# A change to a kernel

A Trainium2 kernel in raw Bass. Each change is traced through the code before it is run; then its result is given, and at the end why.

## The inputs

From the reference program:

~~~python
kernel_name = 'mk_adaln_d1_jaxref_r4_db5dc2'
_drawn_inputs = setup_inputs
def setup_inputs(seed: int=0):
    np.random.seed(seed)
    _w = jnp.asarray
    def _L0_attn_setup():
        import jax, jax.numpy as jnp
        import numpy as np
        NEG_INF = -1e+30
        key = jax.random.key(seed)
        k1, k2, k3 = jax.random.split(key, 3)
        B, S, D, H = (4, 512, 256, 16)
        dk = D // H
        x = jax.random.normal(k1, (B, S, D), dtype=jnp.float32)
        bound = 1.0 / np.sqrt(D)
        W_qkv = jax.random.uniform(k2, (3, H, dk, D), dtype=jnp.float32, minval=-bound, maxval=bound)
        W_o = jax.random.uniform(k3, (D, H * dk), dtype=jnp.float32, minval=-bound, maxval=bound)
        return {'x': x, 'W_qkv': W_qkv, 'W_o': W_o}
    _L0_attn_in = _L0_attn_setup()
    def _L0_ffn_setup():
        import jax, jax.numpy as jnp
        import numpy as np
        N_EMBD = 256
        EXPERT_SIZES = [(4, 256), (4, 512)]
        TOP_K = 2
        B, S = (1, 512)
        WIDTHS = []
        for count, size in EXPERT_SIZES:
            WIDTHS += [size] * count
        OFFSETS = np.concatenate([[0], np.cumsum(WIDTHS)]).astype(np.int64)
        E = len(WIDTHS)
        TOTAL_W = int(OFFSETS[-1])
        MAX_W = max(WIDTHS)
        def _stack_experts(w1, w2):
            W1e, W2e = ([], [])
            for e in range(E):
                off, wd = (int(OFFSETS[e]), WIDTHS[e])
                pad = MAX_W - wd
                W1e.append(jnp.pad(w1[:, off:off + wd], ((0, 0), (0, pad))))
                W2e.append(jnp.pad(w2[off:off + wd, :], ((0, pad), (0, 0))))
            return (jnp.stack(W1e), jnp.stack(W2e))
        key = jax.random.key(seed)
        k1, k2, k3, k4 = jax.random.split(key, 4)
        x = jax.random.normal(k1, (B, S, N_EMBD), jnp.float32)
        router_w = jax.random.normal(k2, (E, N_EMBD), jnp.float32) * 0.02
        w1 = jax.random.truncated_normal(k3, -3.0, 3.0, (N_EMBD, TOTAL_W), jnp.float32) * 0.02
        w2 = jax.random.truncated_normal(k4, -3.0, 3.0, (TOTAL_W, N_EMBD), jnp.float32) * 0.02
        return {'x': x, 'router_w': router_w, 'w1': w1, 'w2': w2}
    _L0_ffn_in = _L0_ffn_setup()
    _L0_c = _w((lambda *s: np.random.randn(*s).astype(np.float32) * 0.05)(4, 256))
    _L0_wmod = _w((lambda *s: np.random.randn(*s).astype(np.float32) * 0.05)(256, 6 * 256) * 256 ** (-0.5))
    _d = {'L0_attn_x': _L0_attn_in['x'], 'L0_attn_W_qkv': _L0_attn_in['W_qkv'], 'L0_attn_W_o': _L0_attn_in['W_o'], 'L0_ffn_router_w': _L0_ffn_in['router_w'], 'L0_ffn_w1': _L0_ffn_in['w1'], 'L0_ffn_w2': _L0_ffn_in['w2'], 'L0_c': _L0_c, 'L0_wmod': _L0_wmod}
    _x0 = _d['L0_attn_x']
    _d['L0_attn_x'] = jax.random.normal(jax.random.fold_in(jax.random.key(seed), 1), (4, 2048, 256), dtype=_x0.dtype)
    del _x0
    return _d
def setup_inputs(seed=0):
    import zlib
    import numpy as np
    out = dict(_drawn_inputs(seed))
    spreads = {}
    factors = {'L0_attn_W_qkv': 8.0,
     'L0_attn_W_o': 8.0,
     'L0_ffn_router_w': 7.796,
     'L0_ffn_w1': 7.461,
     'L0_ffn_w2': 6.823,
     'L0_c': 5.581,
     'L0_wmod': 5.455}
    for name, (base, spread) in spreads.items():
        noise = np.random.default_rng([zlib.crc32(name.encode()), seed]).standard_normal(out[name].shape)
        drawn = base * np.exp(spread * noise) if base else spread * noise
        out[name] = jnp.asarray(drawn.astype(out[name].dtype))
    for name, factor in factors.items():
        out[name] = (out[name] * factor).astype(out[name].dtype)
    return out
~~~

## The kernel

This version passes the check below. Parts that the changes do not touch are left out, as marked.

~~~python
from contextlib import ExitStack
from dataclasses import dataclass
from typing import Any
import concourse.bass as bass
from concourse import mybir
F32 = mybir.dt.float32
F32R = mybir.dt.float32r
BF16 = mybir.dt.bfloat16
I32 = mybir.dt.int32
ALU = mybir.AluOpType
ACT = mybir.ActivationFunctionType
AX = mybir.AxisListType
P = 128
B, S, D, H = 4, 2048, 256, 16
DK = D // H
T = B * S
KK = D // P
TB = 512
TT = TB // P
NBLK = T // TB
BPB = S // TB
# ... lines 22 to 24 left out
HG = 4
NG = B * H // HG
QT = S // P
PARTS = 3
STACK = 6 * DK
VW = 2 * DK
WIDTHS = [256] * 4 + [512] * 4
E = len(WIDTHS)
# ... lines 33 to 36 left out
UNITS = [(j, kt, max(0, kt - TT * j) * P) for j in range(BPB) for kt in range(TT * (j + 1))]
NU = len(UNITS)
# ... lines 39 to 63 left out
TURN = NU - 4
def chunk_plan():
    steps = [(n, k) for n in range(NU) for k in range(POINTS)]
# ... lines 67 to 70 left out
    span, total = sum(main_cost[n] for n, _ in early + late), sum(chunk_cost)
    ahead, share = 0, 0
    while share * span < total * sum(main_cost[n] for n, _ in late):
        share += chunk_cost[ahead]
        ahead += 1
    plan = [[] for _ in range(POINTS * NU)]
    for part, order in ((early, range(ahead, NC)), (late, range(ahead))):
        c, done, spent = order.start, 0, 0
        part_span, part_total = sum(main_cost[n] for n, _ in part), sum(chunk_cost[c] for c in order)
# ... lines 80 to 84 left out
                c += 1
        assert c == order.stop
    return ahead, plan
# ... lines 88 to 99 stand in the diff
    for g in range(NG):
# ... lines 101 to 118 stand in the diff
        def _(sp):
            for s in counts[0::4]:
                sp.sem_inc(s, FIRST)
# ... lines 122 to 139 left out
def adaln_layer(nc, x, wqkv_t, wo_t, rw_t, w1, w2, c_t, wmod, out):
    q_parts = nc.dram_tensor("q_parts", (D, PARTS, T), BF16, kind="Internal").ap()
    k_parts = nc.dram_tensor("k_parts", (D, PARTS, T), BF16, kind="Internal").ap()
    v_ones = nc.dram_tensor("v_ones", (T, H * VW), F32, kind="Internal").ap()
    contexts = nc.dram_tensor("contexts", (H * VW, T), F32, kind="Internal").ap()
    dens = nc.dram_tensor("dens", (NBLK, H, TB), F32, kind="Internal").ap()
    inverses = nc.dram_tensor("inverses", (NBLK, H, TB), F32, kind="Internal").ap()
    rows_out = nc.dram_tensor("rows_out", (E * CAP + TB, ROW), F32, kind="Internal").ap()
    acc = nc.dram_tensor("acc", (T + TB, D), F32, kind="Internal").ap()
    with ExitStack() as whole:
        def sb(name, shape, dt=F32, at=whole):
            return at.enter_context(nc.sbuf_tensor(name, shape, dt))
# ... lines 152 to 159 left out
        def bank(n, count=1):
# ... lines 161 to 169 left out
        keep = Keep(before=sb("before", [P, P]), ones=sb("ones_b", [P, P]), lower=sb("lower", [P, E, E]),
                    upto=sb("upto", [P, E, E]), token=sb("token", [P, T // P], I32), first_i=sb("first_i", [P, E], I32),
                    first=sb("first", [P, E]), used=sb("used", [P, E]), mod_rows=sb("mod_rows", [P, B, 2, D]),
                    gate_inv=sb("gate_inv", [P, B, D]), masks=sem("masks"))
# ... lines 174 to 178 left out
        attend(nc, sb, sem, bank, x, q_parts, k_parts, v_ones, contexts, dens, inverses, rows_out, acc,
# ... lines 180 to 184 left out
def block1(nc, sb_, sem, sems, counts, bank, x, wqkv_t, wo_t, rw_t, c_t, wmod, q_parts, k_parts, v_ones,
           wo_s, rw_s, ident, mod_t, gates, w_in):
    with ExitStack() as own:
        def sb(name, shape, dt=F32):
            return sb_(name, shape, dt, own)
# ... lines 190 to 218 left out
        rooted, inverted = sems("rooted"), sems("inverted")
# ... lines 220 to 225 left out
        with nc.Block() as block:
            @block.sync
            def _(sp):
# ... lines 229 to 246 left out
                for p in range(2):
                    sp.wait_ge(stored[p], FIRST + 16 * 5 * NBLK // 2)
# ... lines 249 to 267 left out
            def _(act):
# ... lines 269 to 276 left out
                nc.scalar.activation(wqkv_hi[:, :, :], wqkv_s[:, :, :], ACT.Copy).then_inc(wqkv_split, 1)
                act.wait_ge(ones_set, 2)
                def part_1(p, i, o):
# ... lines 280 to 282 left out
                    nc.scalar.activation(parts[p][:, o, 0, :], bank(2 + o), ACT.Copy).then_inc(part1[p], 1)
                def part_2(p, i, o):
                    act.wait_ge(rest1[p], FIRST + 4 * i + o + 1)
                    nc.scalar.activation(parts[p][:, o, 1, :], rest[:, o, :], ACT.Copy).then_inc(part2[p], 1)
                def values(p, i, half):
                    act.wait_ge(v_mm[p], FIRST + 2 * i + half + 1)
                    nc.scalar.activation(
                        vt[p][:, 2 * half:2 * half + 2, :, 0:DK],
                        bank(6 + half).rearrange("p (t h c) -> p t h c", t=2, h=H), ACT.Copy).then_inc(v_done[p], 1)
                def high_parts(p, i):
                    for k in range(KK):
                        act.wait_ge(ht_done[p], FIRST + KK * i + k + 1)
                        nc.scalar.activation(ht_hi[p][:, k, :], ht[p][:, k, :], ACT.Copy).then_inc(ht_high[p], 1)
# ... lines 296 to 325 left out
            def _(dve):
# ... lines 327 to 329 left out
                nc.vector.reciprocal(ce[:, :, :], ce[:, :, :]).then_inc(c_steps, 1)
# ... lines 331 to 365 left out
                def normalise(p, i):
                    dve.wait_ge(rooted[p], FIRST + i + 1)
                    nc.vector.reciprocal(rstd[p][:, :], rstd[p][:, :]).then_inc(inverted[p], 1)
                    dve.wait_ge(inverted[p], FIRST + i + 1)
# ... lines 370 to 500 left out
class Choice:
    def __init__(self, sb, name, places=1):
        self.gate_e = sb(f"gate_e_{name}", [P, TT, E])
# ... lines 504 to 547 left out
    def count(self, nc, tile, keep):
# ... lines 549 to 573 left out
def attend(nc, sb_, sem, bank, x, q_parts, k_parts, v_ones, contexts, dens, inverses, rows_out, acc,
           wo_s, rw_s, ident, mod_t, gates, w_in, keep, arena, w1, w2, w1_raw, w2_raw, raw_in, tiles):
    with ExitStack() as own:
        def sb(name, shape, dt=F32):
            return sb_(name, shape, dt, own)
        heads = arena[0:STACK + PARTS, :].bitcast(BF16)
        qs = heads[:, 0:HR * S].rearrange("p (r s) -> p r s", r=HR)
        qh = [qs[:, r, :] for r in range(HR)]
        kh = [heads[:, (HR + r) * S:(HR + r + 1) * S] for r in range(HR)]
        vs = [sb(f"vs{p}", [P, QT, HG, VW]) for p in range(2)]
        probs = [sb(f"probs{k}", [P, HG, TB]) for k in range(PB)]
# ... lines 585 to 588 left out
        maxima = [sb(f"maxima{p}", [P, HG, QT]) for p in range(2)]
        early = sb("early", [P, HG, QT, (S - 1) // CW])
        early_max = sb("early_max", [P, HG, QT])
        neg = [sb(f"neg{p}", [HG * QT, PARTS, P], BF16) for p in range(2)]
        neg_rest = sb("neg_rest", [HG * QT, P])
# ... lines 594 to 600 stand in the diff
        stats = sb("stats_b", [P, TT, 6])
        mv = sb("mv_b", [P, TT, 2])
        rstd = sb("rstd_b", [P, TT])
        choice = Choice(sb, "a")
# ... lines 605 to 617 left out
        heads_in = [sem(f"heads_in{r}") for r in range(HR)]
        v_in = [sem(f"v_in{p}") for p in range(2)]
        max_mm, max_done, max_all, max_t = sem("max_mm"), sem("max_done"), sem("max_all"), sem("max_t")
        neg_done, neg_in = sem("neg_done"), sem("neg_in")
        s_mm, exp_done, pv_mm, ctx_done = sem("s_mm"), sem("exp_done"), sem("pv_mm"), sem("ctx_done")
        ctx_stored = [sem(f"ctx_stored{k}") for k in range(2)]
        mod_mm, mod_steps = sem("modb_mm"), sem("modb_steps")
        sums_in, inverted, inverse_out = sem("sums_in"), sem("sums_inverted"), sem("inverse_out")
# ... lines 626 to 630 left out
        r_steps, count_mm, placed, used_done = sem("r_steps"), sem("count_mm"), sem("placed"), sem("used_done")
        over_done, over_out, sent = sem("over_done"), sem("over_out"), sem("sent")
        raw_zero, table_steps = sem("raw_zero"), sem("table_steps")
# ... lines 634 to 640 stand in the diff
        def slot_bank(kind, g, k):
            return bank(4 + SLOT[kind, g, k] % MS)
        with nc.Block() as block:
            def fetch(engine, n, done):
                cols = slice(n * TB, (n + 1) * TB)
                if n:
                    engine.wait_ge(h2_done, TT * n)
                    engine.wait_ge(over_out, 16 * n)
                else:
                    engine.wait_ge(mod_steps, 2 + B)
                for k in range(KK):
                    heads = slice(k * H // KK, (k + 1) * H // KK)
                    engine.dma_start(num[:, k, :], contexts[heads.start * VW:heads.stop * VW, cols].rearrange(
                        "(h c) t -> h c t", c=VW)[:, 0:DK, :]).then_inc(done, 16)
                    engine.dma_start(den[:, k, :], inverses[n][heads, :].unsqueeze(1).to_broadcast(
                        [H // KK, DK, TB])).then_inc(done, 16)
                engine.dma_start(xres[:, :, :], x[cols, :].rearrange("(t p) d -> p t d", p=P)
                                    ).then_inc(done, 16)
            @block.sync
            def _(sp):
                def load(a):
                    g, h = divmod(a, HG)
                    b, hg = divmod(g, NG // B)
                    if a >= HR:
                        sp.wait_ge(s_mm, NS * ((a - HR) // HG + 1))
                    rows = slice((hg * HG + h) * DK, (hg * HG + h + 1) * DK)
                    toks = slice(b * S, (b + 1) * S)
                    for side, src, same in ((qh[a % HR], q_parts, False), (kh[a % HR], k_parts, True)):
                        for r0, n, other in ((0, 3, 0), (3 * DK, 2, 1), (5 * DK, 1, 2)):
# ... lines 670 to 673 left out
                            sp.dma_start(side[r0:r0 + n * DK, :], s).then_inc(heads_in[a % HR], 16)
                def load_v(g):
                    b, hg = divmod(g, NG // B)
                    if g >= 2:
                        sp.wait_ge(pv_mm, NU * (g - 1))
                    src = v_ones[b * S:(b + 1) * S, hg * (HG * VW):(hg + 1) * (HG * VW)]
                    sp.dma_start(vs[g % 2][:, :, :, :].rearrange("p t h c -> p t (h c)"),
                                 src.rearrange("(t p) c -> p t c", p=P)).then_inc(v_in[g % 2], 16)
                def store(g, j):
                    b, hg = divmod(g, NG // B)
                    sp.wait_ge(ctx_done, BPB * g + j + 1)
                    sp.dma_start(contexts[hg * P:(hg + 1) * P, b * S + j * TB:b * S + (j + 1) * TB],
                                 ctx_out[j % 2][:, :]).then_inc(ctx_stored[j % 2], 16)
                    sp.dma_start(dens[b * BPB + j, hg * HG:(hg + 1) * HG, :],
# ... lines 688 to 709 stand in the diff
                    sp.wait_ge(s_mm, NS * NG)
                    sp.wait_ge(raw_zero, 2)
                    for k in range(KK):
# ... lines 713 to 719 left out
                for a in range(HG):
                    load(a)
                load_v(0)
                for a in range(HG, HR):
# ... lines 724 to 726 left out
                for g in range(NG):
                    for a in range(HG * g + HR - HG, HG * (g + 1) + HR - HG):
                        if HR <= a < HG * NG:
                            load(a)
                    if g:
# ... lines 732 to 739 stand in the diff
                            late_inverses(NBLK - BPB + j)
                            fetch(sp, NBLK - BPB + j, late_ctx_in)
                    if g + 1 < NG:
                        put_neg(g + 1)
                store(NG - 1, BPB - 1)
                late_inverses(NBLK - 1)
                fetch(sp, NBLK - 1, late_ctx_in)
                load_weights()
                for k in range(2):
                    sp.wait_ge(ctx_stored[k], 32 * NG * BPB // 2)
            @block.gpsimd
            def _(pool):
# ... lines 752 to 756 left out
                for r in range(HR):
                    pool.wait_ge(tables_set, 2 + r)
                    nc.gpsimd.memset(kh[r][STACK:STACK + PARTS, :], 1.0).then_inc(tables_set, 1)
                pool.wait_ge(tables_set, 2 + HR)
                nc.gpsimd.memset(row[:, :, :], 0.0).then_inc(tables_set, 1)
                nc.gpsimd.iota(empty_id[:, :], [[P, TT]], T, 1).then_inc(tables_set, 1)
                pool.wait_ge(tables_set, 4 + HR)
                nc.gpsimd.tensor_copy(row[:, :, D + E:D + E + 1].bitcast(I32), empty_id[:, :].unsqueeze(2)).then_inc(tables_set, 1)
                pool.wait_ge(tables_set, 5 + HR)
# ... lines 766 to 784 left out
                for i in range(FILLS):
                    if i >= 2:
                        pool.wait_ge(empty_out[i % 2], 16 * (i // 2) + 16 * TT * (1 - i % 2))
                    nc.gpsimd.dma_start(rows_out[i * TB:(i + 1) * TB, :].rearrange("(t p) c -> p t c", p=P),
# ... lines 789 to 805 stand in the diff
                                          keep.token[:, n * TT:(n + 1) * TT].unsqueeze(2)).then_inc(token_done, 1)
                def send(n):
# ... lines 808 to 810 left out
                    for t in range(TT):
                        for c in range(2):
                            nc.gpsimd.indirect_dma_start(
                                rows_out[:, :], bass.IndirectOffsetOnAxis(ap=choice.place[:, c, t:t + 1], axis=0),
                                row[:, t, :], None).then_inc(sent, 16)
                def store_over(n):
                    pool.wait_ge(over_done, n + 1)
# ... lines 818 to 825 stand in the diff
                    store_over(n)
                for n in LATE:
                    name_tokens(n)
                    store_over(n)
                    if n == NBLK - 1:
                        pool.wait_ge(s_mm, NS * NG)
# ... lines 832 to 834 left out
                pool.wait_ge(sent, 128 * NBLK)
                pool.wait_ge(over_out, 16 * NBLK)
            @block.scalar
            def _(act):
                def context(g, j):
                    act.wait_ge(pv_mm, NU * g + UNITS_TO[j])
                    if 2 * g + j // 2:
                        act.wait_ge(ctx_stored[j % 2], 32 * (2 * g + j // 2))
                    nc.scalar.activation(ctx_out[j % 2][:, :], bank(3), ACT.Copy).then_inc(ctx_done, 1)
                def root(n):
                    act.wait_ge(var_done, (2 * TT + 1) * (n + 1))
# ... lines 846 to 858 stand in the diff
                        if (u, h) == (u0 + 4, 2):
                            root(n)
                        for k in range(KK):
                            if (u, h) == (u0 + 6, 2 + k):
                                turned(n, k)
# ... lines 864 to 870 stand in the diff
                        for h in range(HG):
                            if h == 2 and u == LAG - 1 and g:
# ... lines 873 to 875 left out
                            at = HG * u + h
                            if g == NG - 1:
                                late(u, h)
                            elif n >= 0:
                                if at == SCORES_TO[DEVIATION] + 6:
                                    root(n)
                                for k in range(KK):
                                    if at == SCORES_TO[TRANSPOSE[k]] + 1:
                                        turned(n, k)
                                if at == SCORES_TO[ROUTE] + 1:
                                    router_exp(n)
                            s = NS * g + HG * u + h
# ... lines 888 to 890 left out
                context(NG - 1, BPB - 1)
                for u in range(NU, LATE[NBLK - 1] + 8):
                    for h in range(HG):
                        late(u, h)
            @block.vector
            def _(dve):
# ... lines 897 to 901 left out
                def chunk(g, c):
# ... lines 903 to 907 left out
                    tile = slot_bank("chunk", g, c)[:, 0:w]
# ... lines 909 to 915 left out
                def turn(g):
# ... lines 917 to 920 left out
                    dve.wait_ge(max_all, 2 * g + 1)
                    nc.vector.tensor_tensor(maxima[p][:, :, :], maxima[p][:, :, :], early_max[:, :, :], ALU.max
# ... lines 923 to 929 stand in the diff
                    nc.vector.scalar_tensor_tensor(out=neg_rest[:, :], in0=m, scalar=-1.0, in1=neg[p][:, 0, :],
                                                   op0=ALU.mult, op1=ALU.subtract).then_inc(neg_done, 1)
                    dve.wait_ge(neg_done, 4 * g + 2)
                    nc.vector.tensor_copy(neg[p][:, 1, :], neg_rest[:, :]).then_inc(neg_done, 1)
                    dve.wait_ge(neg_done, 4 * g + 3)
                    nc.vector.tensor_tensor(neg[p][:, 2, :], neg_rest[:, :], neg[p][:, 1, :], ALU.subtract
                                            ).then_inc(neg_done, 1)
                def widen():
                    for w in range(2):
                        nc.vector.tensor_copy(work[w][:, :].rearrange("p (k n) -> p k n", n=P),
                                              mod_t[:, 2 + w, :, :].rearrange("p k b -> p (k b)").unsqueeze(2).to_broadcast(
                                                  [P, KK * B, P])).then_inc(mod_steps, 1)
                def mod_row(b):
                    dve.wait_ge(mod_mm, b + 1)
                    nc.vector.tensor_copy(keep.mod_rows[:, b, :, :], slot_bank("mod", 1, b).rearrange(
                        "p (w d) -> p w d", w=2)).then_inc(mod_steps, 1)
                def gate_inverse(b):
                    nc.vector.reciprocal(keep.gate_inv[:, b, :], gates[:, b, D:2 * D]).then_inc(mod_steps, 1)
                def first_places():
                    dve.wait_ge(keep.masks, 10)
# ... lines 950 to 961 stand in the diff
                    else:
                        dve.wait_ge(late_ctx_in, 16 * (2 * KK + 1) * (n - EARLY_BLOCKS + 1))
                    nc.vector.tensor_tensor(num[:, :, :], num[:, :, :], den[:, :, :], ALU.mult).then_inc(ctx_norm, 1)
                def gate_attention(n, half):
                    dve.wait_ge(o_mm, 2 * n + half + 1)
# ... lines 967 to 973 stand in the diff
                    dve.wait_ge(gated_done, 2 * n + half + 1)
                    ts = slice(2 * half, 2 * half + 2)
# ... lines 976 to 996 left out
                def modulate(n):
                    dve.wait_ge(rooted, n + 1)
                    nc.vector.reciprocal(rstd[:, :], rstd[:, :]).then_inc(rstd_done, 1)
# ... lines 1000 to 1007 left out
                def over_gate(n):
                    if n == 0:
                        dve.wait_ge(mod_steps, 2 + 2 * B)
# ... lines 1011 to 1015 left out
                def count(n):
                    dve.wait_ge(count_mm, n + 1)
# ... lines 1018 to 1024 stand in the diff
                        gate_attention(n, half)
                    for half in range(2):
                        residual(n, half)
                    statistics(n)
                    deviation(n)
                    centre(n)
# ... lines 1031 to 1037 stand in the diff
                    choice.share(nc, dve, n, RS, r_steps, row)
                    count(n)
                def entry(step, ins):
# ... lines 1041 to 1047 stand in the diff
                                widen()
                            if c in MOD:
                                mod_row(MOD.index(c))
                            if c in GATE_INVERSE:
                                gate_inverse(GATE_INVERSE.index(c))
# ... lines 1053 to 1060 stand in the diff
                                gate_attention(n, PROJECT.index(c))
                            if c in RESIDUAL:
                                residual(n, RESIDUAL.index(c))
                            if c == STATISTICS:
                                statistics(n)
                            if c == DEVIATION:
                                deviation(n)
                            if c == CENTRE:
                                centre(n)
                            if c == MODULATE:
                                modulate(n)
                            if c == PROBABILITY:
                                dve.wait_ge(r_exp, n + 1)
                                choice.compare(nc, dve, n, RS, r_steps, keep)
                            if c == RANK:
                                choice.order(nc, dve, n, RS, r_steps, keep)
                            if c == SHARE:
                                choice.share(nc, dve, n, RS, r_steps, row)
                            if c == COUNT:
                                count(n)
                            if c == OVER:
# ... lines 1082 to 1087 stand in the diff
                dve.wait_ge(used_done, NBLK + 2)
                entry(1, nc.vector.tensor_tensor(need[:, :], keep.used[:, :], keep.first[:, :], ALU.subtract))
                entry(2, nc.vector.tensor_scalar(need[:, :], need[:, :], float(TB - 1), None, ALU.add))
                entry(3, nc.vector.tensor_copy(need_i[:, :], need[:, :]))
# ... lines 1092 to 1110 left out
            def _(pe):
                pe.wait_ge(tables_set, 2 + HR)
                pe.wait_ge(mask_set, 3)
                pe.wait_ge(w_in, 32)
                def take(kind, g, k):
                    slot = SLOT[kind, g, k]
                    if slot >= MS:
                        pe.wait_ge(*freed(slot - MS))
                    return bank(4 + slot % MS)
                def max_chunk(g, c):
                    h, t, k0, w, _ = CHUNKS[c]
                    a = HG * g + h
                    if c == 0 or CHUNKS[c - 1][0] != h:
                        pe.wait_ge(heads_in[a % HR], 96 * (a // HR + 1))
                    tile = take("chunk", g, c)
                    nc.tensor.matmul(tile[:, 0:w], qh[a % HR][0:STACK, t * P:(t + 1) * P],
                                     kh[a % HR][0:STACK, k0:k0 + w], start=True, stop=True).then_inc(max_mm, 1)
                def max_turn(g):
                    pe.wait_ge(max_all, 2 * (g + 1))
                    nc.tensor.transpose(take("turn", g, 0)[0:HG * QT, 0:P],
                                        maxima[g % 2][:, :, :].rearrange("p h t -> p (h t)"), ident[:, :]
                                        ).then_inc(max_t, 1)
                def mod_rows(b):
                    tile = take("mod", 1, b)
                    pe.wait_ge(mod_steps, 2)
                    for w in range(2):
                        for k in range(KK):
                            mm = nc.tensor.matmul(tile[:, w * D + k * P:w * D + (k + 1) * P],
                                                  work[w][:, (k * B + b) * P:(k * B + b + 1) * P], ident[:, :],
# ... lines 1140 to 1146 stand in the diff
                            mm = nc.tensor.matmul(tile[:, t * D:(t + 1) * D],
                                                  num[:, k, (2 * half + t) * P:(2 * half + t + 1) * P], wo_s[:, k, :],
# ... lines 1149 to 1161 stand in the diff
                            mm = nc.tensor.matmul(tile[:, t * E:(t + 1) * E], h2t[:, k, t * P:(t + 1) * P],
# ... lines 1163 to 1174 stand in the diff
                        if c in PROJECT:
                            project(n, PROJECT.index(c))
                        if c in TRANSPOSE:
                            transposes(n, TRANSPOSE.index(c))
                        if c == ROUTE:
                            route(n)
                        if c == COUNT:
                            count(n)
                    max_chunk(g, c)
                def late(u, k):
                    for n, u0 in LATE.items():
                        for half in range(2):
                            if (u, k) == (u0 + 1, 1 + 2 * half):
                                project(n, half)
                        for half in range(KK):
                            if (u, k) == (u0 + 6, 1 + half):
                                transposes(n, half)
                        if (u, k) == (u0 + 7, 1):
                            route(n)
                        if (u, k) == (u0 + 9, 1):
                            count(n)
                def score(g, u, h):
# ... lines 1197 to 1203 stand in the diff
                                          qh[a % HR][:, j * TB + q0:(j + 1) * TB], start=True, stop=not DIAG[u])
                    if DIAG[u]:
# ... lines 1206 to 1208 left out
                def p_v(g, u):
# ... lines 1210 to 1214 left out
                    pe.wait_ge(exp_done, NS * g + HG * (u + 1))
                    for h in range(HG):
# ... lines 1217 to 1220 left out
                def step(g):
                    def chunks(n):
                        if g == NG - 1:
                            late(*divmod(n, POINTS))
                            return
                        for c in PLAN[n]:
                            if n < POINTS * TURN:
                                stream(g + 1, c)
                            elif g + 2 < NG:
# ... lines 1230 to 1258 left out
def experts(nc, sb_, sem, bank, rows_out, acc, ident, w1_raw, w2_raw, raw_in, tiles):
    with ExitStack() as own:
        def sb(name, shape, dt=F32):
            return sb_(name, shape, dt, own)
# ... lines 1263 to 1283 left out
        with nc.Block() as block:
# ... lines 1285 to 1331 left out
            def _(act):
# ... lines 1333 to 1349 left out
                def high_rows(i):
                    p = i % 2
                    for k in range(KK):
# ... lines 1353 to 1355 left out
                        nc.scalar.activation(h_hi[p][:, k, :], bank(6 + k), ACT.Copy).then_inc(g_hi, 1)
                def weigh(i):
# ... lines 1358 to 1362 left out
                    for t in range(TT):
                        nc.scalar.activation(y[p][:, t, :], bank(2 + 2 * p + t // 2)[:, (t % 2) * D:(t % 2 + 1) * D],
                                             ACT.Copy, scale=share[i % 3][:, t:t + 1]).then_inc(y_done, 1)
# ... lines 1366 to 1370 left out
                def high_hidden(q):
# ... lines 1372 to 1374 left out
                    nc.scalar.activation(hid_hi[q % HB][:, :], hid[q % HB][:, :], ACT.Copy).then_inc(hi_done, 1)
# ... lines 1376 to 1510 left out
def gate_out(nc, sb_, sem, acc, gates, out):
    with ExitStack() as own:
# ... lines 1513 to 1516 left out
        with nc.Block() as block:
# ... lines 1518 to 1535 left out
            def _(sp):
                for n in range(NBLK):
                    load(sp, n)
                sp.wait_ge(out_done, 16 * NBLK)
# ... lines 1540 to 1577 left out
~~~

## The check

Each version is built for the chip and then run in the instruction-level simulator with its race detector on. The run must end, and the outputs must be finite and agree with the reference within bounds. A version can fail by a data race, a semaphore race, a deadlock, NaN or inf, wrong values, a read of memory that it has not written, or a refusal by the build. The simulator fills memory that was never written with NaN and refuses most reads of bytes that still belong to an earlier tile.

## Change 1, to the kernel above

~~~diff
--- before.py
+++ after.py
@@ -88,12 +88,12 @@
 AHEAD, PLAN = chunk_plan()
 HR = 9
 FILLS = (E * CAP + TB) // TB
-LATE = {NBLK - 5: 2, NBLK - 4: 12, NBLK - 3: 21, NBLK - 2: 31, NBLK - 1: NU + 1}
+LATE = {NBLK - 4: 10, NBLK - 3: 20, NBLK - 2: 30, NBLK - 1: NU + 1}
 EARLY_BLOCKS = NBLK - len(LATE)
 WIDEN, MOD, GATE_INVERSE, FIRST_PLACES = 20, (30, 34, 38, 42), (60, 80, 100, 120), 140
-INVERT, CONTEXT, PROJECT, RESIDUAL, STATISTICS, DEVIATION = 32, 50, (56, 60), (66, 70), 75, 79
-CENTRE, MODULATE, TRANSPOSE, ROUTE, PROBABILITY, RANK = 84, 90, (97, 101), 110, 120, 123
-SHARE, COUNT, OVER = 126, 136, 146
+INVERT, CONTEXT, PROJECT, RESIDUAL, STATISTICS, DEVIATION = 36, 54, (60, 64), (70, 74), 79, 83
+CENTRE, MODULATE, TRANSPOSE, ROUTE, PROBABILITY, RANK = 88, 94, (101, 105), 113, 123, 126
+SHARE, COUNT, OVER = 129, 138, 148
 SCORES_TO = {c: HG * (n // POINTS) + (1, 2, 2, 3, 4)[n % POINTS] for n, cs in enumerate(PLAN) for c in cs}
 def psum_stream():
     uses = []
@@ -101,18 +101,20 @@
         for c in range(NC):
             if g == 1 and c in MOD:
                 uses.append(("mod", g, MOD.index(c)))
-            if g > BPB:
+            if g >= BPB:
                 for kind, at in (("project", PROJECT), ("transpose", TRANSPOSE), ("route", (ROUTE,)), ("count", (COUNT,))):
                     if c in at:
                         uses.append((kind, g, at.index(c)))
             uses.append(("chunk", g, c))
         uses.append(("turn", g, 0))
     for n in LATE:
-        uses += [(kind, n + BPB + 1, k) for kind, k in (("project", 0), ("project", 1), ("transpose", 0),
+        uses += [(kind, n + BPB, k) for kind, k in (("project", 0), ("project", 1), ("transpose", 0),
                                                          ("transpose", 1), ("route", 0), ("count", 0))]
     return uses
 STREAM = psum_stream()
 SLOT = {use: n for n, use in enumerate(STREAM)}
+def neg_stores(g):
+    return sum(PARTS if HG * m % HR <= HR - HG else 2 * PARTS for m in range(g + 1))
 def count_from_first(nc, counts):
     with nc.Block() as block:
         @block.sync
@@ -594,7 +596,7 @@
         ctx_out = [sb(f"ctx_out{k}", [P, TB]) for k in range(2)]
         empty_id = sb("empty_id", [P, TT], I32)
         work = [sb(f"work{k}", [P, KK * TB]) for k in range(4)]
-        sums = sb("sums", [P, BPB * H * TB // P])
+        sums = sb("sums", [P, H * TB // P])
         num, den, h2t = (w[:, :].rearrange("p (k t) -> p k t", k=KK) for w in work[0:3])
         centred, over, gated, xres = (w[:, :].rearrange("p (t d) -> p t d", t=TT) for w in work)
         row = sb("row", [P, TT, ROW])
@@ -634,7 +636,7 @@
         late_sums_in, late_inverse_out, late_ctx_in = sem("late_sums_in"), sem("late_inverse_out"), sem("late_ctx_in")
         def freed(slot):
             kind, g, k = STREAM[slot]
-            n = g - BPB - 1
+            n = g - BPB
             return {"chunk": (max_done, NC * g + k + 1), "turn": (neg_done, 4 * g + 2), "mod": (mod_steps, 2 + k + 1),
                     "project": (gated_done, 2 * n + k + 1), "transpose": (h2t_done, KK * n + k + 1),
                     "route": (r_exp, n + 1), "count": (used_done, n + 3)}[kind]
@@ -688,22 +690,23 @@
                                  ctx_out[j % 2][DK:P:VW, :]).then_inc(ctx_stored[j % 2], 16)
                 def put_neg(g):
                     sp.wait_ge(neg_done, 4 * (g + 1))
-                    for h in range(HG):
+                    first = HG * g % HR
+                    run = min(HG, HR - first)
+                    for h0, r0, heads in ((0, first, run), (run, 0, HG - run))[0:1 if run == HG else 2]:
                         for n in range(PARTS):
-                            sp.dma_start(qh[(HG * g + h) % HR][STACK + n:STACK + n + 1, :].rearrange(
-                                "a (t c) -> a t c", c=P), neg[g % 2][h * QT:(h + 1) * QT, n, :]).then_inc(neg_in, 16)
+                            sp.dma_start(qs[STACK + n:STACK + n + 1, r0:r0 + heads, :].rearrange("a h (t c) -> a (h t) c", c=P),
+                                         neg[g % 2][h0 * QT:(h0 + heads) * QT, n, :]).then_inc(neg_in, 16)
                 def late_inverses(n):
-                    i = n - (NBLK - BPB)
-                    for k in range(2):
-                        sp.wait_ge(ctx_stored[k], 32 * (2 * (NG - 1) + (n % BPB + 2 - k) // 2))
+                    i, j = n - EARLY_BLOCKS, n % BPB
+                    sp.wait_ge(ctx_stored[j % 2], 32 * (2 * (NG - 1) + j // 2 + 1))
                     if i:
                         sp.wait_ge(late_inverse_out, 16 * i)
                     else:
-                        sp.wait_ge(inverse_out, 16 * (B - 1))
-                    sp.dma_start(sums[:, 0:H * TB // P], dens[n].rearrange("h (c t) -> (h c) t", t=H * TB // P)
+                        sp.wait_ge(inverse_out, 16 * n)
+                    sp.dma_start(sums[:, :], dens[n].rearrange("h (c t) -> (h c) t", t=H * TB // P)
                                  ).then_inc(late_sums_in, 16)
-                    sp.wait_ge(inverted, B - 1 + i + 1)
-                    sp.dma_start(inverses[n].rearrange("h (c t) -> (h c) t", t=H * TB // P), sums[:, 0:H * TB // P]
+                    sp.wait_ge(inverted, n + 1)
+                    sp.dma_start(inverses[n].rearrange("h (c t) -> (h c) t", t=H * TB // P), sums[:, :]
                                  ).then_inc(late_inverse_out, 16)
                     sp.wait_ge(late_inverse_out, 16 * (i + 1))
                 def load_weights():
@@ -732,8 +735,6 @@
                         store(g - 1, BPB - 1)
                         if g + 1 < NG:
                             load_v(g + 1)
-                    if g + 1 == NG:
-                        fetch(sp, NBLK - BPB - 1, late_ctx_in)
                     for j in range(BPB - 1):
                         store(g, j)
                         if g + 1 == NG:
@@ -789,17 +790,17 @@
                                         row[:, :, :]).then_inc(empty_out[i % 2], 16)
                 for k in range(2):
                     pool.wait_ge(empty_out[k], 16 * ((FILLS + 1 - k) // 2) + 16 * TT * (1 - k))
-                def inverses_of(b):
-                    for k in range(2):
-                        pool.wait_ge(ctx_stored[k], 64 * (NG // B) * (b + 1))
-                    if b:
-                        pool.wait_ge(inverse_out, 16 * b)
-                    nc.gpsimd.dma_start(sums[:, :], dens[b * BPB:(b + 1) * BPB].rearrange(
-                        "n h (c t) -> (n h c) t", t=BPB * H * TB // P)).then_inc(sums_in, 16)
-                    pool.wait_ge(inverted, b + 1)
-                    nc.gpsimd.dma_start(inverses[b * BPB:(b + 1) * BPB].rearrange(
-                        "n h (c t) -> (n h c) t", t=BPB * H * TB // P), sums[:, :]).then_inc(inverse_out, 16)
-                    pool.wait_ge(inverse_out, 16 * (b + 1))
+                def inverses_of(n):
+                    g, j = BPB * (n // BPB + 1) - 1, n % BPB
+                    pool.wait_ge(ctx_stored[j % 2], 32 * (2 * g + j // 2 + 1))
+                    if n:
+                        pool.wait_ge(inverse_out, 16 * n)
+                    nc.gpsimd.dma_start(sums[:, :], dens[n].rearrange("h (c t) -> (h c) t", t=H * TB // P)
+                                        ).then_inc(sums_in, 16)
+                    pool.wait_ge(inverted, n + 1)
+                    nc.gpsimd.dma_start(inverses[n].rearrange("h (c t) -> (h c) t", t=H * TB // P), sums[:, :]
+                                        ).then_inc(inverse_out, 16)
+                    pool.wait_ge(inverse_out, 16 * (n + 1))
                 def name_tokens(n):
                     pool.wait_ge(sent, 128 * n)
                     nc.gpsimd.tensor_copy(row[:, :, D + E:D + E + 1].bitcast(I32),
@@ -818,8 +819,7 @@
                     nc.gpsimd.dma_start(acc[n * TB:(n + 1) * TB, :].rearrange("(t p) d -> p t d", p=P),
                                         over[:, :, :]).then_inc(over_out, 16)
                 for n in range(EARLY_BLOCKS):
-                    if n % BPB == 0:
-                        inverses_of(n // BPB)
+                    inverses_of(n)
                     fetch(pool, n, ctx_in)
                     name_tokens(n)
                     send(n)
@@ -846,13 +846,13 @@
                     nc.scalar.activation(rstd[:, :], rstd[:, :], ACT.Sqrt).then_inc(rooted, 1)
                 def turned(n, k):
                     act.wait_ge(t_mm, KK * n + k + 1)
-                    nc.scalar.activation(h2t[:, k, :], slot_bank("transpose", n + BPB + 1, k), ACT.Copy
+                    nc.scalar.activation(h2t[:, k, :], slot_bank("transpose", n + BPB, k), ACT.Copy
                                          ).then_inc(h2t_done, 1)
                 def router_exp(n):
                     act.wait_ge(r_mm, n + 1)
                     if n:
                         act.wait_ge(r_steps, RS * n)
-                    nc.scalar.activation(choice.gate_e[:, :, :], slot_bank("route", n + BPB + 1, 0)[:, 0:TT * E].rearrange(
+                    nc.scalar.activation(choice.gate_e[:, :, :], slot_bank("route", n + BPB, 0)[:, 0:TT * E].rearrange(
                         "p (t e) -> p t e", e=E), ACT.Exp, scale=-1.0).then_inc(r_exp, 1)
                 def late(u, h):
                     for n, u0 in LATE.items():
@@ -864,7 +864,7 @@
                         if (u, h) == (u0 + 7, 2):
                             router_exp(n)
                 for g in range(NG):
-                    n = g - BPB
+                    n = g - BPB + 1
                     for u, (j, kt, q0) in enumerate(UNITS):
                         if NU * g + u >= PB:
                             act.wait_ge(pv_mm, NU * g + u - PB + 1)
@@ -923,7 +923,7 @@
                                             ).then_inc(max_all, 1)
                     dve.wait_ge(max_t, g + 1)
                     if g >= 2:
-                        dve.wait_ge(neg_in, 16 * HG * PARTS * (g - 1))
+                        dve.wait_ge(neg_in, 16 * neg_stores(g - 2))
                     m = slot_bank("turn", g, 0)[0:HG * QT, 0:P]
                     nc.vector.tensor_scalar(neg[p][:, 0, :], m, -1.0, None, ALU.mult).then_inc(neg_done, 1)
                     dve.wait_ge(neg_done, 4 * g + 1)
@@ -950,12 +950,12 @@
                     nc.vector.tensor_copy(keep.first[:, :], keep.first_i[:, :]).then_inc(used_done, 1)
                     dve.wait_ge(used_done, 1)
                     nc.vector.tensor_copy(keep.used[:, :], keep.first[:, :]).then_inc(used_done, 1)
-                def invert(b):
-                    dve.wait_ge(sums_in, 16 * (b + 1))
+                def invert(n):
+                    if n < EARLY_BLOCKS:
+                        dve.wait_ge(sums_in, 16 * (n + 1))
+                    else:
+                        dve.wait_ge(late_sums_in, 16 * (n - EARLY_BLOCKS + 1))
                     nc.vector.reciprocal(sums[:, :], sums[:, :]).then_inc(inverted, 1)
-                def late_invert(n):
-                    dve.wait_ge(late_sums_in, 16 * (n - (NBLK - BPB) + 1))
-                    nc.vector.reciprocal(sums[:, 0:H * TB // P], sums[:, 0:H * TB // P]).then_inc(inverted, 1)
                 def normalise_contexts(n):
                     if n < EARLY_BLOCKS:
                         dve.wait_ge(ctx_in, 16 * (2 * KK + 1) * (n + 1))
@@ -967,7 +967,7 @@
                     if n:
                         dve.wait_ge(r_mm, n)
                     nc.vector.tensor_tensor(gated[:, 2 * half:2 * half + 2, :],
-                                            slot_bank("project", n + BPB + 1, half).rearrange("p (t d) -> p t d", d=D),
+                                            slot_bank("project", n + BPB, half).rearrange("p (t d) -> p t d", d=D),
                                             gates[:, n // BPB, 0:D].unsqueeze(1).to_broadcast([P, 2, D]),
                                             ALU.mult).then_inc(gated_done, 1)
                 def residual(n, half):
@@ -1018,7 +1018,7 @@
                     if n:
                         dve.wait_ge(sent, 128 * n)
                     choice.put(nc, dve, n, RS, r_steps, used_done, n + 3, placed,
-                               slot_bank("count", n + BPB + 1, 0), keep)
+                               slot_bank("count", n + BPB, 0), keep)
                 def late(n):
                     normalise_contexts(n)
                     for half in range(2):
@@ -1031,7 +1031,7 @@
                     modulate(n)
                     over_gate(n)
                     if n + 1 < NBLK:
-                        late_invert(n + 1)
+                        invert(n + 1)
                     dve.wait_ge(r_exp, n + 1)
                     choice.compare(nc, dve, n, RS, r_steps, keep)
                     choice.order(nc, dve, n, RS, r_steps, keep)
@@ -1041,7 +1041,7 @@
                     ins.then_inc(table_steps, 1)
                     dve.wait_ge(table_steps, step + 1)
                 for g in range(NG):
-                    n = g - BPB - 1
+                    n = g - BPB
                     for c in range(NC):
                         if g == 1:
                             if c == WIDEN:
@@ -1053,8 +1053,8 @@
                             if c == FIRST_PLACES:
                                 first_places()
                         if n >= 0:
-                            if c == INVERT and n % BPB == 0:
-                                invert(n // BPB)
+                            if c == INVERT:
+                                invert(n)
                             if c == CONTEXT:
                                 normalise_contexts(n)
                             if c in PROJECT:
@@ -1082,6 +1082,7 @@
                                 over_gate(n)
                         chunk(g, c)
                     turn(g)
+                invert(EARLY_BLOCKS)
                 for n in LATE:
                     late(n)
                 entry(0, nc.vector.tensor_copy(tile_f[:, :], tile_i[:, :]))
@@ -1140,7 +1141,7 @@
                                                   start=True, stop=True)
                     mm.then_inc(mod_mm, 1)
                 def project(n, half):
-                    tile = take("project", n + BPB + 1, half)
+                    tile = take("project", n + BPB, half)
                     pe.wait_ge(ctx_norm, n + 1)
                     for t in range(2):
                         for k in range(KK):
@@ -1149,13 +1150,13 @@
                                                   start=(k == 0), stop=(k == KK - 1))
                     mm.then_inc(o_mm, 1)
                 def transposes(n, k):
-                    tile = take("transpose", n + BPB + 1, k)
+                    tile = take("transpose", n + BPB, k)
                     pe.wait_ge(h2_done, TT * (n + 1))
                     for t in range(TT):
                         mm = nc.tensor.transpose(tile[:, t * P:(t + 1) * P], row[:, t, k * P:(k + 1) * P], ident[:, :])
                     mm.then_inc(t_mm, 1)
                 def route(n):
-                    tile = take("route", n + BPB + 1, 0)
+                    tile = take("route", n + BPB, 0)
                     pe.wait_ge(h2t_done, KK * (n + 1))
                     for t in range(TT):
                         for k in range(KK):
@@ -1163,12 +1164,12 @@
                                                   rw_s[:, k, :], start=(k == 0), stop=(k == KK - 1))
                     mm.then_inc(r_mm, 1)
                 def count(n):
-                    tile = take("count", n + BPB + 1, 0)
+                    tile = take("count", n + BPB, 0)
                     pe.wait_ge(r_steps, RS * n + 8)
                     pe.wait_ge(keep.masks, 10)
                     choice.count(nc, tile, keep).then_inc(count_mm, 1)
                 def stream(g, c):
-                    n = g - BPB - 1
+                    n = g - BPB
                     if g == 1 and c in MOD:
                         mod_rows(MOD.index(c))
                     if n >= 0:
@@ -1197,7 +1198,7 @@
                     j, kt, q0 = UNITS[u]
                     a, s = HG * g + h, NS * g + HG * u + h
                     if u == 0 and h == 0:
-                        pe.wait_ge(neg_in, 16 * HG * PARTS * (g + 1))
+                        pe.wait_ge(neg_in, 16 * neg_stores(g))
                     if s >= SB:
                         pe.wait_ge(exp_done, s - SB + 1)
                     mm = nc.tensor.matmul(bank(s % SB)[:, q0:TB], kh[a % HR][:, kt * P:(kt + 1) * P],
~~~

### Trace

1. Hunks in order.
 - `LATE` drops block 11 and has keys 12 to 15. `EARLY_BLOCKS` becomes 12. Constants from `INVERT` to `OVER` move by 2 to 4 chunks.
 - `psum_stream`: blocks join at `g >= BPB`, with slot key `n + BPB`. New `neg_stores`.
 - `sums` shrinks to `[P, H*TB//P]`; `freed` uses `n = g - BPB`.
 - `put_neg`: one DMA per part and per run of heads, into `qs`.
 - `late_inverses`: new waits on `ctx_stored`, `inverse_out`, `inverted`.
 - SP's `fetch` of block 11 goes away.
 - `inverses_of(n)` works per block on Pool, called for each early block.
 - ACT: `turned`, `router_exp` and the loop's `n = g - BPB + 1`.
 - DVE: wait on `neg_stores(g - 2)`, a merged `invert(n)`, the shift of `n`, one added `invert(EARLY_BLOCKS)`.
 - PE: the key and the `n` shift, and `score` waits on `neg_stores(g)`.

2. Block bookkeeping. T = 8192, so NBLK = 16, BPB = 4 and NG = 16. DVE and PE use `n = g - BPB`: g = 4 gives block 0 and g = 15 gives block 11, so 12 early blocks, equal to `EARLY_BLOCKS`. PE runs `stream(g + 1, c)` during `step(g)`, so ACT at step 3 must serve block 0: 3 - 4 + 1 = 0. At step 14 it serves 11; step 15 takes `late`. Slot keys run 4 to 15 early and 16 to 19 late, and `freed` subtracts 4. Every printed `slot_bank` and `take` of these kinds uses `n + BPB`. Orders agree: uses are appended project, transpose, route, count, then chunk, as `stream` issues them.

3. `put_neg` shape. HR = 9, `first = 4g % 9`. For g = 0, first = 0, run = 4, one piece. For g = 2, first = 8, run = 1: pieces (0, 8, 1) and (1, 0, 3). For g = 4, first = 7: (0, 7, 2), (2, 0, 2). The destination is one partition; `h` steps S = 2048 = 16*128, so `(h t)` merges into one step of 128. The source is up to 64 partitions by 128 in order h*QT + t, matching the `"p h t -> p (h t)"` transpose. Partitions are crossed only in dim 0 of each side, as the Trainium skill's DMA rules ask. Both sides are BF16, so no cast on this HWDGE queue.

4. Count on `neg_in`. `4m % 9 <= 5` means run = 4 and 3 stores, else 6. Sequence for m = 0..6: 3, 3, 6, 3, 6, 3, 6, matching the pieces. Could a later `put_neg` fill an earlier wait? `put_neg(g + 1)` is issued after `store(g, 2)`, whose `ctx_done` follows scores of group g, which already waited for `neg_stores(g)`. So batches do not overlap, and `neg_stores(g - 2)` in `turn(g)` is equally sound. Closed.

5. Slots overwritten by `put_neg(g + 1)`: head 4(g+1)+h replaces head 4g-5+h, at most 4g-2, in group g-1. Its scores are complete by the time of `store(g, 2)`. Groups g and g+1 use eight distinct slots of nine. Closed.

6. Inversion reads. `inverses_of(n)` with g = 4(n//4)+3: for n = 0 it waits `ctx_stored[0] >= 32*7`. Groups 0 to 2 give six pairs, and (3, 0) is the seventh. For n = 3: `ctx_stored[1] >= 32*8`. Could store (g, j+2) help to meet the wait? `context(g, j+2)` first waits `ctx_stored >= 32*(2g + (j+2)//2)`, exactly the earlier total. Each wait therefore means that both DMAs of that pair landed, and all earlier groups of the batch at this j. `fetch` reads only those columns of `contexts`.

7. `sums`: `dens[n]` is 16 x 512, with t = 64 giving 128 rows of 64; the new tile is [128, 64]. Load, reciprocal and store are chained by `sums_in`, `inverted >= n + 1` and `inverse_out >= 16*(n + 1)` before the next load. SP's first late load waits `inverse_out >= 16*12`, Pool's full total. Later ones wait `late_inverse_out`. `inverted` rises once per block in order 0..11, then 12 by the added call, then 13 to 15 by `invert(n + 1)` in `late`. Closed.

8. Fetches. Pool now does 0..11 on `ctx_in`; SP does 12..15 on `late_ctx_in`, with `n - EARLY_BLOCKS + 1` = 1..4. SP's `fetch(13)` needs `h2_done` and `over_out` of block 12. In `late(12)`, `over_gate` precedes `invert(13)`, so no circle forms there. `fetch(0)` waits `mod_steps >= 6`, reached in stream 1, long before stream 4.

9. New dependence: block 4m at stream 4m+4 runs during step 4m+3 and needs context (4m+3, 0) of that same step. Does DVE stop at `c == INVERT` = 36 while PE needs DVE to reach the P·V of unit 3? UNITS has NU = 40, and units 0 to 3 finish j = 0. Slots bank 4 up suggest MS of at most 4, so PE can go to about chunk 39 while DVE waits. SP does not block first: at g = 3 its loads a = 17..20 wait only for `s_mm` of three groups.

10. Estimate of the plan, whose costs, CW and LAG are left out. Assume costs follow widths and CW = 512, which gives 160 chunks. The last three units weigh 768 of the 16384 columns that the plan counts, so `AHEAD` is about 10. Units 0 to 3 weigh 1280, bringing the stream to about chunk 23. Full-width units then take about 2100 chunk columns each: chunk 36 falls near unit 7 and chunk 40 near unit 8. P·V of unit 3 is issued at unit 3 + LAG, as `u == LAG - 1` for the previous group's last context shows. With LAG up to 3 it is issued at unit 6, before PE can stall. A LAG of 4 would be close. The printed lines show no circle, but the margin is thin.

11. Other shifted gaps. `DEVIATION` 83 to `MODULATE` 94 keeps 11 chunks; ACT's `root` needs about six more scores. `TRANSPOSE[1]` 105 to `ROUTE` 113 is 8 chunks, and `turned` needs one more score than chunk 105 had; eight chunks at about four per unit span that. `ROUTE` 113 to `PROBABILITY` 123 keeps 10. `SHARE` 129 to `COUNT` 138 is 9, and DVE reaches 129 with chunks already issued. `OVER` 148 lies below 160.

12. Late schedule. Block 12 projects at unit 11 and needs P·V of unit 3. Block 13 projects at 21 and needs unit 11. Block 14 projects at 31 and needs unit 23, leaving 8 units for the lag. Block 15 projects after NU. `count` at u0 + 9 precedes the next `project` at u0 + 11, so slot order holds.

13. Weighing. Slots, semaphore totals, shapes and buffer ownership all agree. The riskiest new access is block 4m's `invert` inside the step that makes its context: `pool.wait_ge(ctx_stored[j % 2], 32 * (2 * g + j // 2 + 1))` orders the data, and the move of `INVERT` to 36 appears to leave PE enough issued work. A deadlock there is the only remaining candidate, resting on unseen constants. The forecast is a pass.

Verdict before the run: it passes the check (chance of passing: 76 in 100).

### Result

The version deadlocked.

~~~text
DeadlockException: Deadlock detected!
simulate(): machine quiescent with 19 timeline(s) still parked — deadlock:
  core 0 I-18734: parked on SemWait { wait: SyncWait { sync_type: semaphore, id: 204, ant_name: Some("late_sums_in"), wait_mode: sem_ge_imm, wait_value: Some(64), wait_reg: None }, receive_overhead_ns: 7 }
  core 0 I-2365: parked on SemWait { wait: SyncWait { sync_type: semaphore, id: 172, ant_name: Some("ctx_done"), wait_mode: sem_ge_imm, wait_value: Some(64), wait_reg: None }, receive_overhead_ns: 0 }
  core 0 I-3307: parked on SemWait { wait: SyncWait { sync_type: semaphore, id: 197, ant_name: Some("placed"), wait_mode: sem_ge_imm, wait_value: Some(15), wait_reg: None }, receive_overhead_ns: 8 }
[cut]
~~~

## Trying a fix

`late_sums_in` >= 64 is 16 * (15 - 12 + 1): DVE stands in `invert(15)`, called by `late(14)` before `choice.compare`. SP, waiting for `ctx_done` >= 64, stands in `store(15, 3)`, which precedes `late_inverses(15)`. `placed` >= 15 is likely Pool's wait in `send(14)`. The change set block 14 to 30, so PE issues `count(14)` at unit 39, the last of NU = 40. It waits for `r_steps` that DVE makes only after `invert(15)`, so PE cannot finish the scores and P·V that `context(15, 3)` needs: a circle. The former 31 put the count at 40. A repair must keep `count(14)` beyond the last unit; restoring 31 does that and leaves DVE's order alone. Counts 12 and 13, at units 19 and 29, need only contexts ending with units 11 and 23, so they likely stand.

~~~diff
--- before.py
+++ after.py
@@ -89,5 +89,5 @@
 HR = 9
 FILLS = (E * CAP + TB) // TB
-LATE = {NBLK - 4: 10, NBLK - 3: 20, NBLK - 2: 30, NBLK - 1: NU + 1}
+LATE = {NBLK - 4: 10, NBLK - 3: 20, NBLK - 2: 31, NBLK - 1: NU + 1}
 EARLY_BLOCKS = NBLK - len(LATE)
 WIDEN, MOD, GATE_INVERSE, FIRST_PLACES = 20, (30, 34, 38, 42), (60, 80, 100, 120), 140
~~~

`count(14)` moves to unit 40, where the passing kernel had it, so PE can issue the last scores first and SP can reach `late_inverses(15)`. Project, transposes and route of block 14 move to 32, 37 and 38 on PE, with ACT following from the same table. Slot order holds, since block 15 projects at 42. No buffer or total changes. The remaining risk is a later fault in the tail or the lag in left-out lines. Chance of passing: 90 in 100.

The patched version passed the check.

The pass confirms that `count(14)` at unit 40 breaks the circle; no chip ran it. That PE issues the last P·V before it serves unit 40 rests on left-out lines, which the pass bears out. The patch cures the fault and gives up one line's shift: block 14's late slots start one unit later. "A repair must keep `count(14)` beyond the last unit" is too strong: running `invert(15)` after block 14's router steps is another place. Pool's wait in `send(14)` was a guess at left-out lines.

## Why change 1 failed

The rule comes from the code's waits: whatever PE awaits inside the last group must not stand, in DVE's order, behind work that needs that group's last context. Before the change `NBLK - 2: 31` kept to it, although `late_invert(n + 1)` stood in the same place. The Trainium skill's PSUM page says that VectorE's queue is strict FIFO and that matmuls start in program order, so a chip would hang too (not run).

The trace in hindsight. Step 12 failed. It checked that each `project` finds its P·V and that `count` precedes the next `project`, but never put 30 + 9 = 39 beside NU = 40, nor asked which DVE work `count(14)` awaits. Printed lines gave both: `if (u, k) == (u0 + 9, 1)` with `pe.wait_ge(r_steps, RS * n + 8)`, and `invert(n + 1)` ahead of `choice.compare`. Its "u0 + 11" also fails for block 14: block 15 has u0 = 41 and projects at 42, not 41.

Step 7 closed `inverted` as "13 to 15 by `invert(n + 1)` in `late`", taking the order of increments without asking what `invert(15)` waits for. Step 8 tested only `fetch(13)` for a circle; the last block was never run by hand. Step 13 was false in calling a deadlock at the early `INVERT` "the only remaining candidate". The patched version keeps that early schedule, so the worry of steps 9 and 10 did not materialise in the check.

To carry over. When a change moves a block's slot in a software pipeline, run the last such block by hand: if PE waits on DVE inside the final units, check that DVE's earlier in-order waits do not need those units to finish.
